# Rescheduling the sync and GpSimd streams of `chain_pass`: store of gathered edge rows, bias adds and indirect gathers

A Trainium2 kernel in raw Bass, reviewed for correctness before it was run.

## The reference

~~~python
import numpy as np
import jax
import jax.numpy as jnp
def _softmax(x, axis=-1):
    return jax.nn.softmax(x, axis=axis)
def _gelu(x):
    return jax.nn.gelu(x, approximate=True)
def _silu(x):
    return jax.nn.silu(x)
def _sigmoid(x):
    return jax.nn.sigmoid(x)
def _layernorm(x, axis=-1, eps=1e-05):
    m = jnp.mean(x, axis=axis, keepdims=True)
    v = jnp.var(x, axis=axis, keepdims=True)
    return (x - m) / jnp.sqrt(v + eps)
def _scatter_add(tgt, idx, src, axis=0):
    return tgt.at[idx].add(src)
def _segment_sum(src, seg, n):
    return jax.ops.segment_sum(src, seg, n)
kernel_name = 'mk_gnn_resnorm_d4_gnn_r64_15e35f'
def setup_inputs(seed: int=0):
    np.random.seed(seed)
    _w = jnp.asarray
    def _rec_inputs():
        import jax
        import jax.numpy as jnp
        _gk = jax.random.key(seed)
        x = -0.0003713 + 1 * jax.random.normal(jax.random.fold_in(_gk, 1), (100000, 128), jnp.float32)
        src = jax.random.randint(jax.random.fold_in(_gk, 2), (25000,), 0, 100000, jnp.int32)
        dst = jax.random.randint(jax.random.fold_in(_gk, 3), (25000,), 0, 100000, jnp.int32)
        _o = jnp.argsort(dst, stable=True)
        src = src[_o]
        dst = dst[_o]
        edge_weight = jax.random.uniform(jax.random.fold_in(_gk, 14), (25000,), jnp.float32, 0.0, 1)
        return (x, src, dst, edge_weight)
    x, src, dst, edge_weight = _rec_inputs()
    def _L0_gnn_setup():
        import jax, jax.numpy as jnp
        import numpy as np
        N_NODES = 100000
        N_EDGES = 9375
        DIM = 128
        key = jax.random.key(seed)
        ks = jax.random.split(key, 7)
        scale = 1.0 / np.sqrt(DIM)
        h = jax.random.normal(ks[0], (N_NODES, DIM), dtype=jnp.float32)
        edges = jax.random.randint(ks[1], (2, N_EDGES), 0, N_NODES, dtype=jnp.int32)
        Wq = jax.random.normal(ks[2], (DIM, DIM), dtype=jnp.float32) * scale
        Wk = jax.random.normal(ks[3], (DIM, DIM), dtype=jnp.float32) * scale
        Wv = jax.random.normal(ks[4], (DIM, DIM), dtype=jnp.float32) * scale
        Wp = jax.random.normal(ks[5], (DIM, DIM), dtype=jnp.float32) * scale
        bp = jnp.zeros((DIM,), dtype=jnp.float32)
        return {'h': h, 'edges': edges, 'Wq': Wq, 'Wk': Wk, 'Wv': Wv, 'Wp': Wp, 'bp': bp}
    _L0_gnn_all = _L0_gnn_setup()
    _L0_gnn_in = {k: v for k, v in _L0_gnn_all.items() if k in ('Wq', 'Wk', 'Wv', 'Wp', 'bp')}
    del _L0_gnn_all
    def _L1_gnn_setup():
        import jax, jax.numpy as jnp
        import numpy as np
        N, E, D = (100000, 500000, 128)
        key = jax.random.key(seed)
        ks = jax.random.split(key, 8)
        s = 1.0 / np.sqrt(D)
        return {'node_feat': jax.random.normal(ks[0], (N, D), dtype=jnp.float32), 'edge_index': jax.random.randint(ks[1], (2, E), 0, N, dtype=jnp.int64), 'W_edge': jax.random.normal(ks[2], (2 * D, D), dtype=jnp.float32) * s, 'b_edge': jnp.zeros((D,), dtype=jnp.float32), 'W1': jax.random.normal(ks[3], (D, D), dtype=jnp.float32) * s, 'b1': jnp.zeros((D,), dtype=jnp.float32), 'W2': jax.random.normal(ks[4], (D, D), dtype=jnp.float32) * s, 'b2': jnp.zeros((D,), dtype=jnp.float32), 'eps': jnp.zeros((1,), dtype=jnp.float32)}
    _L1_gnn_all = _L1_gnn_setup()
    _L1_gnn_in = {k: v for k, v in _L1_gnn_all.items() if k in ('W_edge', 'b_edge', 'W1', 'b1', 'W2', 'b2', 'eps')}
    del _L1_gnn_all
    def _L2_gnn_setup():
        import jax, jax.numpy as jnp
        import numpy as np
        N_NODES = 50000
        N_EDGES = 25000
        D = 128
        def _degree_norm(idx, n_nodes, dtype):
            deg = jax.ops.segment_sum(jnp.ones((idx.shape[0],), dtype=dtype), idx, num_segments=n_nodes)
            return jax.lax.rsqrt(jnp.maximum(deg, 1.0))
        def _graph_conv(h, e_weight, src, dst, W, b, out_norm, in_norm):
            feat_src = h * out_norm[:, None]
            msg = feat_src[src] * e_weight[:, None]
            agg = jax.ops.segment_sum(msg, dst, num_segments=h.shape[0])
            agg = agg * in_norm[:, None]
            return jax.nn.relu(agg @ W + b)
        key = jax.random.key(seed)
        ks = jax.random.split(key, 6)
        x = jax.random.normal(ks[0], (N_NODES, D), dtype=jnp.float32)
        e_weight = jax.random.uniform(ks[1], (N_EDGES,), dtype=jnp.float32)
        src = jax.random.randint(ks[2], (N_EDGES,), 0, N_NODES)
        dst = jax.random.randint(ks[3], (N_EDGES,), 0, N_NODES)
        scale = 1.0 / np.sqrt(D)
        W1 = jax.random.normal(ks[4], (D, D), dtype=jnp.float32) * scale
        W2 = jax.random.normal(ks[5], (D, D), dtype=jnp.float32) * scale
        b1 = jnp.zeros((D,), dtype=jnp.float32)
        b2 = jnp.zeros((D,), dtype=jnp.float32)
        return {'x': x, 'e_weight': e_weight, 'src': src, 'dst': dst, 'W1': W1, 'b1': b1, 'W2': W2, 'b2': b2}
    _L2_gnn_all = _L2_gnn_setup()
    _L2_gnn_in = {k: v for k, v in _L2_gnn_all.items() if k in ('W1', 'b1', 'W2', 'b2')}
    del _L2_gnn_all
    def _L3_gnn_setup():
        import jax, jax.numpy as jnp
        import numpy as np
        N_NODES = 100000
        N_EDGES = 25000
        D_IN = 128
        UNITS = 16
        HEADS = 8
        key = jax.random.key(seed)
        k1, k2, k3, k4, k5 = jax.random.split(key, 5)
        x = jax.random.normal(k1, (N_NODES, D_IN), dtype=jnp.float32)
        edges = jax.random.randint(k2, (N_EDGES, 2), 0, N_NODES, dtype=jnp.int64)
        kernel = jax.random.normal(k3, (D_IN, UNITS * HEADS), dtype=jnp.float32) * (2.0 / (D_IN + UNITS * HEADS)) ** 0.5
        ka1 = jax.random.normal(k4, (1, HEADS, UNITS), dtype=jnp.float32) * 0.1
        ka2 = jax.random.normal(k5, (1, HEADS, UNITS), dtype=jnp.float32) * 0.1
        bias = jnp.zeros((UNITS * HEADS,), dtype=jnp.float32)
        return {'x': x, 'edges': edges, 'kernel': kernel, 'ka1': ka1, 'ka2': ka2, 'bias': bias}
    _L3_gnn_all = _L3_gnn_setup()
    _L3_gnn_in = {k: v for k, v in _L3_gnn_all.items() if k in ('kernel', 'ka1', 'ka2', 'bias')}
    del _L3_gnn_all
    return {'x': x, 'src': src, 'dst': dst, 'edge_weight': edge_weight, 'L0_gnn_Wq': _L0_gnn_in['Wq'], 'L0_gnn_Wk': _L0_gnn_in['Wk'], 'L0_gnn_Wv': _L0_gnn_in['Wv'], 'L0_gnn_Wp': _L0_gnn_in['Wp'], 'L0_gnn_bp': _L0_gnn_in['bp'], 'L1_gnn_W_edge': _L1_gnn_in['W_edge'], 'L1_gnn_b_edge': _L1_gnn_in['b_edge'], 'L1_gnn_W1': _L1_gnn_in['W1'], 'L1_gnn_b1': _L1_gnn_in['b1'], 'L1_gnn_W2': _L1_gnn_in['W2'], 'L1_gnn_b2': _L1_gnn_in['b2'], 'L1_gnn_eps': _L1_gnn_in['eps'], 'L2_gnn_W1': _L2_gnn_in['W1'], 'L2_gnn_b1': _L2_gnn_in['b1'], 'L2_gnn_W2': _L2_gnn_in['W2'], 'L2_gnn_b2': _L2_gnn_in['b2'], 'L3_gnn_kernel': _L3_gnn_in['kernel'], 'L3_gnn_ka1': _L3_gnn_in['ka1'], 'L3_gnn_ka2': _L3_gnn_in['ka2'], 'L3_gnn_bias': _L3_gnn_in['bias']}
def reference(x, src, dst, edge_weight, L0_gnn_Wq, L0_gnn_Wk, L0_gnn_Wv, L0_gnn_Wp, L0_gnn_bp, L1_gnn_W_edge, L1_gnn_b_edge, L1_gnn_W1, L1_gnn_b1, L1_gnn_W2, L1_gnn_b2, L1_gnn_eps, L2_gnn_W1, L2_gnn_b1, L2_gnn_W2, L2_gnn_b2, L3_gnn_kernel, L3_gnn_ka1, L3_gnn_ka2, L3_gnn_bias):
    import jax
    import jax.numpy as jnp
    def _L0_gnn_ref(h, edges, Wq, Wk, Wv, Wp, bp):
        import jax, jax.numpy as jnp
        import numpy as np
        N_NODES = 100000
        N_EDGES = 9375
        DIM = 128
        src, dst = (edges[0], edges[1])
        N, d = h.shape
        q = h @ Wq.T
        k = h @ Wk.T
        v = h @ Wv.T
        scores = jnp.sum(q[dst] * k[src], axis=1) / jnp.sqrt(jnp.asarray(d, h.dtype))
        max_per_dst = jax.ops.segment_max(scores, dst, num_segments=N)
        exp = jnp.exp(jnp.clip(scores - max_per_dst[dst], -50.0, 50.0))
        sum_per_dst = jax.ops.segment_sum(exp, dst, num_segments=N)
        alpha = exp / (sum_per_dst[dst] + 1e-09)
        alpha = jnp.nan_to_num(alpha, nan=0.0, posinf=0.0, neginf=0.0)
        agg = jax.ops.segment_sum(v[src] * alpha[:, None], dst, num_segments=N)
        return jax.nn.relu(agg @ Wp.T + bp + h)
    def _L1_gnn_ref(node_feat, edge_index, W_edge, b_edge, W1, b1, W2, b2, eps):
        import jax, jax.numpy as jnp
        import numpy as np
        N, E, D = (100000, 500000, 128)
        n_nodes = node_feat.shape[0]
        src, dst = (edge_index[0], edge_index[1])
        h_src = node_feat[src]
        h_dst = node_feat[dst]
        edge_emb = jnp.concatenate([h_src, h_dst], axis=1)
        m = jax.nn.relu(edge_emb @ W_edge + b_edge)
        neigh = jax.ops.segment_sum(m, dst, num_segments=n_nodes)
        rst = (1.0 + eps[0]) * node_feat + neigh
        out = jax.nn.relu(rst @ W1 + b1) @ W2 + b2
        return out
    def _L2_gnn_ref(x, e_weight, src, dst, W1, b1, W2, b2):
        import jax, jax.numpy as jnp
        import numpy as np
        N_NODES = 50000
        N_EDGES = 25000
        D = 128
        def _degree_norm(idx, n_nodes, dtype):
            deg = jax.ops.segment_sum(jnp.ones((idx.shape[0],), dtype=dtype), idx, num_segments=n_nodes)
            return jax.lax.rsqrt(jnp.maximum(deg, 1.0))
        def _graph_conv(h, e_weight, src, dst, W, b, out_norm, in_norm):
            feat_src = h * out_norm[:, None]
            msg = feat_src[src] * e_weight[:, None]
            agg = jax.ops.segment_sum(msg, dst, num_segments=h.shape[0])
            agg = agg * in_norm[:, None]
            return jax.nn.relu(agg @ W + b)
        n = x.shape[0]
        out_norm = _degree_norm(src, n, x.dtype)
        in_norm = _degree_norm(dst, n, x.dtype)
        h = x
        for W, b in ((W1, b1), (W2, b2)):
            h_nxt = _graph_conv(h, e_weight, src, dst, W, b, out_norm, in_norm)
            h = h_nxt + h
        return h
    def _L3_gnn_ref(x, edges, kernel, ka1, ka2, bias):
        import jax, jax.numpy as jnp
        import numpy as np
        N_NODES = 100000
        N_EDGES = 25000
        D_IN = 128
        UNITS = 16
        HEADS = 8
        n = x.shape[0]
        src = edges[:, 0]
        tgt = edges[:, 1]
        xp = (x @ kernel).reshape(n, HEADS, UNITS)
        f_t = jnp.sum(xp * ka1, axis=-1)
        f_s = jnp.sum(xp * ka2, axis=-1)
        scores = jax.nn.leaky_relu(f_t[tgt] + f_s[src], negative_slope=0.2)
        seg_max = jax.ops.segment_max(scores, tgt, num_segments=n)
        scores = jnp.exp(scores - seg_max[tgt])
        denom = jax.ops.segment_sum(scores, tgt, num_segments=n) + 1e-07
        scores = scores / denom[tgt]
        out = jax.ops.segment_sum(scores[:, :, None] * xp[src], tgt, num_segments=n)
        out = out.reshape(n, HEADS * UNITS)
        return jax.nn.elu(out + bias)
    edge_index = jnp.stack([src, dst])
    edge_index_t = jnp.stack([src, dst], axis=1)
    x = _layernorm(x + _L0_gnn_ref(x, edge_index, L0_gnn_Wq, L0_gnn_Wk, L0_gnn_Wv, L0_gnn_Wp, L0_gnn_bp), axis=-1)
    x = _layernorm(x + _L1_gnn_ref(x, edge_index, L1_gnn_W_edge, L1_gnn_b_edge, L1_gnn_W1, L1_gnn_b1, L1_gnn_W2, L1_gnn_b2, L1_gnn_eps), axis=-1)
    x = _layernorm(x + _L2_gnn_ref(x, edge_weight, src, dst, L2_gnn_W1, L2_gnn_b1, L2_gnn_W2, L2_gnn_b2), axis=-1)
    x = _layernorm(x + _L3_gnn_ref(x, edge_index_t, L3_gnn_kernel, L3_gnn_ka1, L3_gnn_ka2, L3_gnn_bias), axis=-1)
    return x
_drawn_inputs = setup_inputs
def setup_inputs(seed=0):
    import zlib
    import numpy as np
    out = dict(_drawn_inputs(seed))
    spreads = {'L0_gnn_bp': (0.0, 0.1),
     'L1_gnn_b_edge': (0.0, 0.536),
     'L1_gnn_b1': (0.0, 0.1),
     'L1_gnn_b2': (0.0, 0.1),
     'L2_gnn_b1': (0.0, 0.282),
     'L2_gnn_b2': (0.0, 0.307),
     'L3_gnn_bias': (0.0, 0.1)}
    factors = {'L0_gnn_Wq': 2.853, 'L0_gnn_Wk': 2.912, 'L3_gnn_ka1': 8.0, 'L3_gnn_ka2': 4.138}
    for name, (base, spread) in spreads.items():
        noise = np.random.default_rng([zlib.crc32(name.encode()), seed]).standard_normal(out[name].shape)
        drawn = base * np.exp(spread * noise) if base else spread * noise
        out[name] = jnp.asarray(drawn.astype(out[name].dtype))
    for name, factor in factors.items():
        out[name] = (out[name] * factor).astype(out[name].dtype)
    return out
~~~

## The kernel before

This version passed the check below.

Parts that the change does not touch are left out, as marked.

~~~python
from contextlib import ExitStack, contextmanager
import numpy as np
import concourse.bass as bass
from concourse import mybir
F32 = mybir.dt.float32
BF16 = mybir.dt.bfloat16
I32 = mybir.dt.int32
ALU = mybir.AluOpType
ACT = mybir.ActivationFunctionType
D = 128
T = 4
CH = T * D
UT = 8
DENSE_P = 125
HEADS = 8
UNITS = D // HEADS
TABLE_W = 1024
NO_NODE = 1 << 17
FIRST, LAST, DEGREE = 0, 1, 2
EPS = 1e-5
LOW = -1e30
def padded_slots(n_edges):
    return -(-n_edges // (2 * CH)) * 2 * CH
@contextmanager
def stage(nc, tag, single=(), paired=(), bufs=2):
    s = {n: nc.alloc_semaphore(f"{tag}_{n}") for n in single}
    s.update({n: [nc.alloc_semaphore(f"{tag}_{n}{b}") for b in range(bufs)] for n in paired})
# ... lines 28 to 33 left out
def gnn_kernel(nc, n_nodes, n_edges, args, out):
# ... lines 35 to 41 left out
    def scratch(name, shape, dt=F32):
        return nc.dram_tensor(name, shape, dt, kind="Internal").ap()
# ... lines 44 to 51 left out
    with ExitStack() as ctx:
        def sb(name, shape, dt=F32):
            return ctx.enter_context(nc.sbuf_tensor(name, shape, dt))
# ... lines 55 to 67 left out
        k.conv_c = sb("conv_c", [D, CH])
        k.conv_c1 = sb("conv_c1", [D, CH])
        k.elu_c = sb("elu_c", [D, CH])
        k.neg_half = sb("neg_half", [D, T])
# ... lines 72 to 83 left out
CONSTANTS = [
# ... lines 85 to 89 left out
def hold(eng, s, sem, value):
    eng.wait_ge(sem, value)
    eng.sem_inc(s["held"])
def chunk(ap, c):
    return ap.rearrange("(c t p) f -> c p t f", t=T, p=D)[bass.ds(c, 1)].rearrange("a p t f -> (a p) t f")
def columns(ap, c):
# ... lines 96 to 98 left out
def prepare_weights(k):
    nc, c = k.nc, k.c
    with stage(nc, "w", ["loaded", "zeroed", "block", "product", "copied", "relu", "conv", "low", "exp", "high"]) as s, ExitStack() as ctx:
        ps = [ctx.enter_context(nc.psum_tensor(f"w_ps{n}", [D, D], F32)) for n in range(4)]
        blocks = ctx.enter_context(nc.sbuf_tensor("w_blocks", [D, 2, D], F32))
        low = ctx.enter_context(nc.sbuf_tensor("w_low", [D, CH], F32))
        relu2 = ctx.enter_context(nc.sbuf_tensor("w_relu2", [D, CH], F32))
# ... lines 106 to 120 left out
        def _(dve):
# ... lines 122 to 127 left out
            dve.memset(k.eps_quarter[:], EPS / 4)
            dve.tensor_scalar(k.conv_c1[:], c["b_conv1"][:], 0.0, None, ALU.max).then_inc(s["relu"], 1)
            dve.tensor_scalar(relu2[:], c["b_conv2"][:], 0.0, None, ALU.max).then_inc(s["relu"], 1)
            dve.tensor_scalar(low[:], c["b_3"][:], 0.0, None, ALU.min).then_inc(s["low"], 1)
            dve.wait_ge(s["relu"], 2)
            dve.tensor_tensor(k.conv_c[:], k.conv_c1[:], relu2[:], ALU.add).then_inc(s["conv"], 1)
            dve.wait_ge(s["exp"], 1)
            dve.wait_ge(s["conv"], 1)
# ... lines 136 to 145 left out
def prepare_graph(k):
    nc = k.nc
    A, W = k.table_a, TABLE_W
    half = W // 2
    with stage(nc, "h", ["held", "loaded", "split", "float", "iota", "cleared", "hot", "counted", "count_in", "ranks", "total", "offset", "offset_sb", "ended", "absent", "filled", "table"]) as s, ExitStack() as ctx:
        def sb(name, shape, dt=F32):
            return ctx.enter_context(nc.sbuf_tensor(f"h_{name}", shape, dt))
# ... lines 153 to 166 left out
        ps = [[ctx.enter_context(nc.psum_tensor(f"h_ps{g}{h}", [D, half], F32)) for h in (0, 1)] for g in (0, 1)]
        ps_off = ctx.enter_context(nc.psum_tensor("h_off", [D, 1], F32))
# ... lines 169 to 242 left out
    with stage(nc, "m", ["held", "same", "counted", "degree", "loaded_ix", "skip", "start"], ["loaded"]) as s, ExitStack() as ctx:
        def sb(name, shape, dt=F32):
            return ctx.enter_context(nc.sbuf_tensor(f"m_{name}", shape, dt))
# ... lines 246 to 250 left out
        ps = ctx.enter_context(nc.psum_tensor("m_ps", [D, k.tiles], F32))
# ... lines 252 to 254 left out
        def _(sp):
            def load(i, b):
                src = dst_ext[bass.ds((2 * i + b) * CH, CH + 1)] if not isinstance(i, int) else dst_ext[(2 * i + b) * CH:(2 * i + b + 1) * CH + 1]
                sp.dma_start(dst[:, b], src.partition_broadcast(D)).then_inc(s["loaded"][b], 16)
            sp.dma_start(nxt[:, 0], k.args["dst_cols"]).then_inc(s["loaded_ix"], 16)
# ... lines 260 to 322 left out
LN = ["stats_ready", "moments_ready", "var_eps_ready", "rstd_ready"]
def wait_count(eng, sem, value):
    if not isinstance(value, int) or value > 0:
        eng.wait_ge(sem, value)
BUFS = 4
# ... lines 328 to 355 left out
def hold_count(eng, s, sem, value):
    if not isinstance(value, int) or value > 0:
        hold(eng, s, sem, value)
def uses(pair):
# ... lines 360 to 375 left out
def chain_pass(k, tag, P, tiles, source, final):
    nc, c = k.nc, k.c
    keep = final is None
    norms = 3 if keep else 4
    units = tiles // UT
    half = UT // 2
    W = half * P
    stored = ["stored_x1", "stored_x2", "stored_h1", "stored_x3"] if keep else ["stored_out"]
    single = ["held", "u_ready", "t_ready", "x1_ready", "x1T_ready", "rstT_ready", "hidden_ready", "hT_ready", "z_ready",
              "x2_ready", "h1_ready", "t2_ready", "x3_ready", "out_ready",
              "index_ready", "found", "kept_found", "gathered_rows", "stored_rows"]
    per_norm = [f"{n}{m}" for m in range(norms) for n in ("stats", "joined", "squared", "variance", "root", "inverse", "scale")]
    with stage(nc, tag, single + per_norm, ["loaded"] + stored) as s, ExitStack() as ctx:
        def sb(name, shape, dt=F32):
            return ctx.enter_context(nc.sbuf_tensor(f"{tag}_{name}", shape, dt))
        names = ["x", "u", "t", "x1", "t2", "x3"] + (["x2", "h1"] if keep else ["out"])
        rows = {n: sb(n, [D, 2, UT, D]) for n in names}
        stats = sb("stats", [D, 2, norms, UT, 6])
        small = {n: sb(n, [D, 2, norms, UT]) for n in ("diff", "sum", "both", "square", "both32", "var", "sd", "r", "shift")}
        rstT, hT = sb("rstT", [D, 2, 2, W]), sb("hT", [D, 2, 2, W])
        psT = [[ctx.enter_context(nc.psum_tensor(f"{tag}_psT{b}{h}", [D, CH], F32)) for h in (0, 1)] for b in (0, 1)]
        psO = [[ctx.enter_context(nc.psum_tensor(f"{tag}_psO{b}{h}", [D, CH], F32)) for h in (0, 1)] for b in (0, 1)]
        if not keep:
            index = sb("index", [D, 2, T], I32)
            ends = sb("ends", [D, 2, T, D])
            found = sb("found", [D, T, 4], I32)
        chunks = k.slots // CH
        def view(ap, g):
            if keep:
                v = ap.rearrange("(g t p) f -> g p t f", p=P, t=UT)
            else:
                v = ap.rearrange("(g p t) f -> g p t f", p=P, t=UT)
            return v[bass.ds(g, 1)].rearrange("a p t f -> (a p) t f")
        def R(name, b):
            return rows[name][0:P, b]
        def V(name, n, b):
            return small[name][0:P, b, n]
        def per_row(ap):
            return ap[0:P, 0:D].unsqueeze(1).to_broadcast([P, UT, D])
        def z_tile(b, t):
            return psO[b][t // half][0:P, (t % half) * D:(t % half + 1) * D]
        def turns(engine, turn):
            pairs, odd = units // 2, units % 2
            turn(0, (0, 1), ())
            turn(1, (0, 1), (0, 1))
            with engine.Fori(2, pairs) as i:
                turn(i, (0, 1), (0, 1))
            if odd:
                turn(pairs, (0,), (0, 1))
                turn(pairs + 1, (), (0,))
            else:
                turn(pairs, (), (0, 1))
        block = ctx.enter_context(nc.Block())
        @block.sync
        def _(sp):
            def load(i, b):
                sp.dma_start(R("x", b), view(source, 2 * i + b)).then_inc(s["loaded"][b], 16)
            def store(i, b, ready, name, sem, to):
                hold(sp, s, s[ready], 2 * i + b + 1)
                sp.dma_start(view(to, 2 * i + b), R(name, b)).then_inc(s[sem][b], 16)
            pairs, odd = units // 2, units % 2
            def turn(i, front, back, more=(0, 1)):
                for b in more:
                    hold(sp, s, s["t_ready"], 2 * i + b + 1)
                    load(i + 1, b)
                if keep:
                    for b in back:
                        store(i - 1, b, "x2_ready", "x2", "stored_x2", k.s[2])
                        store(i - 1, b, "h1_ready", "h1", "stored_h1", k.sh)
                    for b in front:
                        store(i, b, "x1_ready", "x1", "stored_x1", k.s[1])
                for b in back:
                    if keep:
                        store(i - 1, b, "x3_ready", "x3", "stored_x3", k.s[3])
                    else:
                        store(i - 1, b, "out_ready", "out", "stored_out", final)
                if not keep and (not isinstance(i, int) or i < chunks):
                    hold(sp, s, s["gathered_rows"], 32 * T * (i + 1))
                    sp.dma_start(chunk(k.s[0], i), ends[:, 0]).then_inc(s["stored_rows"], 16)
                    sp.dma_start(chunk(k.d[0], i), ends[:, 1]).then_inc(s["stored_rows"], 16)
            for b in (0, 1):
                load(0, b)
            turn(0, (0, 1), ())
            with sp.Fori(1, pairs - 1) as i:
                turn(i, (0, 1), (0, 1))
            turn(pairs - 1, (0, 1), (0, 1), more=(0,) if odd else ())
            if odd:
                turn(pairs, (0,), (0, 1), more=())
                turn(pairs + 1, (), (0,), more=())
            else:
                turn(pairs, (), (0, 1), more=())
            if not keep:
                sp.wait_ge(s["stored_rows"], 32 * chunks)
            for n in stored:
                sp.wait_ge(s[n][0], 16 * (pairs + odd))
                sp.wait_ge(s[n][1], 16 * pairs)
        @block.vector
        def _(dve):
            def statistics(j, b, n, tile):
                for t in range(UT):
                    last = dve.bn_stats(stats[0:P, b, n, t], tile(t))
                last.then_inc(s[f"stats{n}"], 1)
            def inverse(j, b, n, shift):
                dve.wait_ge(s[f"root{n}"], 2 * j + b + 1)
                dve.reciprocal(V("r", n, b), V("sd", n, b)).then_inc(s[f"inverse{n}"], 1)
                dve.wait_ge(s[f"inverse{n}"], 2 * j + b + 1)
                if shift:
                    dve.scalar_tensor_tensor(V("shift", n, b), V("sum", n, b), -0.5, V("r", n, b), ALU.mult, ALU.mult).then_inc(s[f"scale{n}"], 1)
            def turn(i, front, back):
                j = i - 1
                for b in front:
                    dve.wait_ge(s["u_ready"], 2 * i + b + 1)
                    wait_count(dve, s["x1_ready"], 2 * j + b + 1)
                    dve.scalar_tensor_tensor(R("t", b), R("u", b), 0.0, R("x", b), ALU.max, ALU.add).then_inc(s["t_ready"], 1)
                    dve.wait_ge(s["t_ready"], 2 * i + b + 1)
                    statistics(i, b, 0, lambda t: rows["t"][0:P, b, t])
                for b in back:
                    dve.wait_ge(s["z_ready"], 2 * j + b + 1)
                    statistics(j, b, 1, lambda t: z_tile(b, t))
                for b in (0, 1):
                    if b in front:
                        inverse(i, b, 0, True)
                    if keep and b in back:
                        inverse(j, b, 1, True)
                for b in back:
                    if keep:
                        dve.wait_ge(s["x2_ready"], 2 * j + b + 1)
                        last = dve.scalar_tensor_tensor(R("t2", b), R("x2", b), 2.0, per_row(k.conv_c), ALU.mult, ALU.add)
                    else:
                        inverse(j, b, 1, False)
# ... lines 506 to 509 left out
                    dve.wait_ge(s["t2_ready"], 2 * j + b + 1)
                    statistics(j, b, 2, lambda t: rows["t2"][0:P, b, t])
                for b in back:
                    inverse(j, b, 2, keep)
                    if keep:
                        continue
                    wait_count(dve, s["out_ready"], 2 * (j - 1) + b + 1)
# ... lines 517 to 520 left out
                    dve.wait_ge(s["x3_ready"], 2 * j + b + 1)
                    statistics(j, b, 3, lambda t: rows["x3"][0:P, b, t])
                if not keep:
                    for b in back:
                        inverse(j, b, 3, True)
            turns(dve, turn)
        @block.gpsimd
        def _(pool):
            def add_bias(i, b):
                hold(pool, s, s["loaded"][b], 16 * (i + 1))
                if not isinstance(i, int) or i > 0:
                    hold(pool, s, s["t_ready"], 2 * (i - 1) + b + 1)
                pool.tensor_tensor(R("u", b), R("x", b), per_row(c["b_p"]), ALU.add).then_inc(s["u_ready"], 1)
            def variance(j, b, n, need_sum):
                st = stats[0:P, b, n]
                at = 2 * j + b + 1
                hold(pool, s, s[f"stats{n}"], at)
                if need_sum:
                    pool.tensor_tensor(V("sum", n, b), st[:, :, 1], st[:, :, 4], ALU.add)
                pool.tensor_tensor(V("diff", n, b), st[:, :, 1], st[:, :, 4], ALU.subtract)
                pool.tensor_tensor(V("both", n, b), st[:, :, 2], st[:, :, 5], ALU.add).then_inc(s[f"joined{n}"], 1)
                hold(pool, s, s[f"joined{n}"], at)
                pool.tensor_tensor(V("square", n, b), V("diff", n, b), V("diff", n, b), ALU.mult)
                pool.tensor_scalar(V("both32", n, b), V("both", n, b), 1.0 / 32, None, ALU.mult).then_inc(s[f"squared{n}"], 1)
                hold(pool, s, s[f"squared{n}"], at)
                pool.tensor_tensor(V("var", n, b), V("square", n, b), V("both32", n, b), ALU.add).then_inc(s[f"variance{n}"], 1)
            def start_gathers(i):
                if not isinstance(i, int) or i > 0:
                    hold(pool, s, s["found"], 16 * T * i)
                    hold(pool, s, s["stored_rows"], 32 * i)
                pool.tensor_copy(index[:, 0], k.src_ix[:, bass.ds(i * T, T)])
                pool.tensor_copy(index[:, 1], k.dst_ix[:, bass.ds(i * T, T)]).then_inc(s["index_ready"], 1)
                hold(pool, s, s["index_ready"], i + 1)
            def gather_tile(i, e, t):
                pool.indirect_dma_start(out=ends[:, e, t], out_offset=None, in_=k.args["x"],
                                        in_offset=bass.IndirectOffsetOnAxis(ap=index[:, e, t:t + 1], axis=0),
                                        bounds_check=k.n_nodes - 1, oob_is_err=False).then_inc(s["gathered_rows"], 16)
            def find_tile(i, t):
                pool.indirect_dma_start(out=found[:, t], out_offset=None, in_=k.table,
                                        in_offset=bass.IndirectOffsetOnAxis(ap=index[:, 0, t:t + 1], axis=0),
                                        bounds_check=k.table_a * TABLE_W - 1, oob_is_err=False).then_inc(s["found"], 16)
            def keep_found(i):
                hold(pool, s, s["found"], 16 * T * (i + 1))
                pool.tensor_copy(k.found[:, bass.ds(i * T, T)], found[:]).then_inc(s["kept_found"], 1)
            def turn(i, front, back, more=(0, 1)):
                j = i - 1
                gathers = not keep and (not isinstance(i, int) or i < chunks)
                for b in front:
                    variance(i, b, 0, True)
                if gathers:
                    start_gathers(i)
                    for t in range(T):
                        find_tile(i, t)
                for b in back:
                    variance(j, b, 1, keep)
                for b in (0, 1):
                    if b in more:
                        add_bias(i + 1, b)
                    if b in back:
                        if keep:
                            hold(pool, s, s["x2_ready"], 2 * j + b + 1)
                            if not isinstance(j, int) or j > 0:
                                hold(pool, s, s["stored_h1"][b], 16 * j)
                            pool.tensor_tensor(R("h1", b), R("x2", b), per_row(k.conv_c1), ALU.add).then_inc(s["h1_ready"], 1)
                        variance(j, b, 2, keep)
                    if gathers:
                        for e in (0, 1):
                            gather_tile(i, e, b)
                for b in (0, 1):
                    if b in back and not keep:
                        variance(j, b, 3, True)
                    if gathers:
                        for e in (0, 1):
                            gather_tile(i, e, 2 + b)
                if gathers:
                    keep_found(i)
            pairs, odd = units // 2, units % 2
            for b in (0, 1):
                add_bias(0, b)
            turn(0, (0, 1), ())
            turn(1, (0, 1), (0, 1))
            with pool.Fori(2, pairs - 1) as i:
                turn(i, (0, 1), (0, 1))
            turn(pairs - 1, (0, 1), (0, 1), more=(0,) if odd else ())
            if odd:
                turn(pairs, (0,), (0, 1), more=())
                turn(pairs + 1, (), (0,), more=())
            else:
                turn(pairs, (), (0, 1), more=())
        @block.scalar
        def _(act):
            def root(j, b, n):
                act.wait_ge(s[f"variance{n}"], 2 * j + b + 1)
                halved = n == 1 and not keep
                act.activation(V("sd", n, b), V("var", n, b), ACT.Sqrt, bias=(k.eps_quarter if halved else k.eps_ln)[0:P, 0:1],
                               scale=1.0 / 16 if halved else 0.25).then_inc(s[f"root{n}"], 1)
            def apply(j, b, n, name, tile, ready):
                act.wait_ge(s[f"scale{n}"], 2 * j + b + 1)
                for t in range(UT):
                    last = act.activation(rows[name][0:P, b, t], tile(t), ACT.Identity, bias=V("shift", n, b)[:, t:t + 1],
                                          scale=V("r", n, b)[:, t:t + 1])
                last.then_inc(s[ready], 1)
            def turn(i, front, back):
                j = i - 1
                for b in front:
                    root(i, b, 0)
                for b in back:
                    root(j, b, 1)
                for b in (0, 1):
                    if b in front:
                        wait_count(act, s["z_ready"], 2 * j + b + 1)
                        if keep:
                            wait_count(act, s["stored_x1"][b], 16 * i)
                        apply(i, b, 0, "x1", lambda t: rows["t"][0:P, b, t], "x1_ready")
                    if keep and b in back:
                        wait_count(act, s["stored_x2"][b], 16 * j)
                        wait_count(act, s["t2_ready"], 2 * (j - 1) + b + 1)
                        wait_count(act, s["h1_ready"], 2 * (j - 1) + b + 1)
                        apply(j, b, 1, "x2", lambda t: z_tile(b, t), "x2_ready")
                for b in (0, 1):
                    if b in front:
# ... lines 642 to 647 left out
                for b in (0, 1):
                    if b in front:
# ... lines 650 to 652 left out
                        last.then_inc(s["hT_ready"], 1)
                    if b in back and not keep:
                        root(j, b, 3)
                for b in back:
                    if keep:
                        wait_count(act, s["stored_x3"][b], 16 * j)
                        apply(j, b, 2, "x3", lambda t: rows["t2"][0:P, b, t], "x3_ready")
                    else:
                        wait_count(act, s["stored_out"][b], 16 * j)
                        apply(j, b, 3, "out", lambda t: rows["x3"][0:P, b, t], "out_ready")
            turns(act, turn)
        @block.tensor
        def _(pe):
            def turn(i, front, back):
# ... lines 667 to 677 left out
                for b in front:
                    wait_count(pe, s["x2_ready" if keep else "t2_ready"], 2 * j + b + 1)
                    for h in (0, 1):
                        pe.matmul(psO[b][h][0:P], c["ones"][0:1, 0:P], c["b_2"][0:1, :], start=True, stop=False, skip_group_check=True)
# ... lines 682 to 689 left out
def attention0_scores(k):
# ... lines 691 to 694 left out
    with stage(nc, "a0", single, ["loaded", "stored_T"]) as s, ExitStack() as ctx:
        def sb(name, shape, dt=F32):
            return ctx.enter_context(nc.sbuf_tensor(f"a0_{name}", shape, dt))
        def bank(name):
            return [ctx.enter_context(nc.psum_tensor(f"a0_{name}{b}", [D, CH], F32)) for b in (0, 1)]
# ... lines 700 to 712 left out
        def _(sp):
            def load(i, b):
                sp.dma_start(src[:, b], chunk(k.s[0], 2 * i + b)).then_inc(s["loaded"][b], 16)
                sp.dma_start(dst[:, b], chunk(k.d[0], 2 * i + b)).then_inc(s["loaded"][b], 16)
            def body(i, more):
                for b in (0, 1):
                    if more:
                        hold(sp, s, s["rowsT_ready"], 2 * i + b + 1)
                        load(i + 1, b)
# ... lines 722 to 790 left out
def attention0_sum(k):
# ... lines 792 to 796 left out
    with stage(nc, "b0", single, ["loaded", "loaded_x", "stored"], BUFS) as s, ExitStack() as ctx:
        def sb(name, shape, dt=F32):
            return ctx.enter_context(nc.sbuf_tensor(f"b0_{name}", shape, dt))
        def bank(name, n=CH):
            return [ctx.enter_context(nc.psum_tensor(f"b0_{name}{b}", [D, n], F32)) for b in range(BUFS)]
# ... lines 802 to 816 left out
        def _(sp):
# ... lines 818 to 822 left out
            def turn(loading, gathering, front, back, older):
                for b in (0, 1):
                    if front:
                        hold_count(sp, s, s["t_ready"], front.before().at(b))
                        sp.dma_start(x[:, front.buf(b)], chunk(k.d[0], q(front, b))).then_inc(s["loaded_x"][front.buf(b)], 16)
                for b in (0, 1):
                    if older:
                        hold(sp, s, s["x1_ready"], older.at(b))
                        sp.dma_start(chunk(k.d[1], q(older, b)), x1[:, older.buf(b)]).then_inc(s["stored"][older.buf(b)], 16)
                for b in (0, 1):
                    if loading:
# ... lines 834 to 909 left out
        def _(dve):
# ... lines 911 to 916 left out
            def turn(loading, gathering, front, back, older):
# ... lines 918 to 933 left out
                if front:
# ... lines 935 to 941 left out
                    for b in both:
                        j = front.buf(b)
                        dve.wait_ge(s["shifted_ready"], front.at(b))
                        dve.tensor_scalar(clipped[:, j], shifted[:, j], -50.0, 50.0, ALU.max, ALU.min).then_inc(s["clipped_ready"], 1)
                if back:
                    for b in both:
# ... lines 948 to 970 left out
def edge_mlp(k):
    nc, c = k.nc, k.c
    pairs = k.pairs
    single = ["held", "start", "index_ready", "rowsT_ready", "srcT_ready", "firstrow_ready", "dstheld_ready", "biased_ready",
              "message_ready", "relu_ready", "sum_ready", "rst_ready", "hidden_ready", "hT_ready", "z_ready", "x2_ready"] + LN
    with stage(nc, "l1", single, ["loaded_s", "loaded_d", "gathered", "stored"], BUFS) as s, ExitStack() as ctx:
        def sb(name, shape, dt=F32):
            return ctx.enter_context(nc.sbuf_tensor(f"l1_{name}", shape, dt))
        def bank(name):
            return [ctx.enter_context(nc.psum_tensor(f"l1_{name}{b}", [D, CH], F32)) for b in range(BUFS)]
        index = sb("index", [D, BUFS, T], I32)
        src, dst, x2 = (sb(n, [D, BUFS, T, D]) for n in ("src", "dst", "x2"))
        srcT, firstrow, dstheld, biased, message, neigh, rst, hT = (
            sb(n, [D, BUFS, CH]) for n in ("srcT", "firstrow", "dstheld", "biased", "message", "neigh", "rst", "hT"))
# ... lines 985 to 990 left out
        def _(sp):
            def load(pair, b):
                j = pair.buf(b)
                sp.dma_start(src[:, j], chunk(k.s[1], pair.n(b))).then_inc(s["loaded_s"][j], 16)
                sp.dma_start(dst[:, j], chunk(k.d[1], pair.n(b))).then_inc(s["loaded_d"][j], 16)
            def turn(loading, gathering, front, back, older):
                for b in (0, 1):
# ... lines 998 to 1000 left out
                for b in (0, 1):
                    if back:
                        hold(sp, s, s["x2_ready"], back.at(b))
                        sp.dma_start(chunk(k.d[2], back.n(b)), x2[:, back.buf(b)]).then_inc(s["stored"][back.buf(b)], 16)
            for parity in (0, 1):
                for b in (0, 1):
# ... lines 1007 to 1011 left out
        def _(pool):
            def gather(pair, b):
                gather_rows(pool, s, index, k.found[:, :, FIRST], pair.n(b), src, k.d[1], k.slots - 1, pair, b)
            def turn(loading, gathering, front, back, older):
                for b in (0, 1):
                    if gathering:
                        gather(gathering, b)
                    if back:
                        j = back.buf(b)
                        rstd(pool, s, k, D, mv[:, j], var_eps[:, j], r[:, j], back.n(b))
            for b in (0, 1):
                gather(Pair(0, 0), b)
            turns(pool, pairs, turn)
        @block.tensor
        def _(pe):
            def turn(loading, gathering, front, back, older):
                if front:
                    for b in (0, 1):
                        j = front.buf(b)
                        wait_count(pe, s["x2_ready"], front.before().at(b))
                        pe.wait_ge(s["gathered"][j], 16 * T * uses(front))
                        pe.wait_ge(s["loaded_d"][j], 16 * uses(front))
# ... lines 1034 to 1085 left out
        def _(dve):
# ... lines 1087 to 1093 left out
            def turn(loading, gathering, front, back, older):
# ... lines 1095 to 1110 left out
                for b in (0, 1):
# ... lines 1112 to 1117 left out
                    if back:
                        j = back.buf(b)
                        dve.wait_ge(s["rstd_ready"], back.at(b))
                        wait_count(dve, s["stored"][j], 16 * uses_before(back))
                        normalise(dve, x2[:, j], z(j), mv[:, j], r[:, j]).then_inc(s["x2_ready"], 1)
                    if front:
                        j = front.buf(b)
# ... lines 1125 to 1127 left out
def convolution(k, tag, own, table, residual, weight, bias, out):
    nc, c = k.nc, k.c
    pairs = k.pairs
    ends = residual is not None
    single = ["held", "start", "index_ready", "weighted_ready", "rowsT_ready", "sum_ready", "product_ready", "scaled_ready", "u_ready",
              "h_ready", "t_ready", "out_ready"] + LN
    with stage(nc, tag, single, ["loaded_s", "loaded_d", "gathered", "stored"], BUFS) as s, ExitStack() as ctx:
        def sb(name, shape, dt=F32):
            return ctx.enter_context(nc.sbuf_tensor(f"{tag}_{name}", shape, dt))
        def bank(name):
            return [ctx.enter_context(nc.psum_tensor(f"{tag}_{name}{b}", [D, CH], F32)) for b in range(BUFS)]
# ... lines 1139 to 1144 left out
        psS, psA = bank("psS"), bank("psA")
        final, final_ready, used = (x3, "out_ready", "t_ready") if ends else (h, "h_ready", "h_ready")
        n_d = 2 if ends else 1
        block = ctx.enter_context(nc.Block())
        @block.sync
        def _(sp):
            def load_src(pair, b):
                j = pair.buf(b)
                sp.dma_start(src[:, j], chunk(own, pair.n(b))).then_inc(s["loaded_s"][j], 16)
            def load_dst(pair, b):
                j = pair.buf(b)
                sp.dma_start(dst[:, j], chunk(table, pair.n(b))).then_inc(s["loaded_d"][j], 16)
                if ends:
                    sp.dma_start(res[:, j], chunk(residual, pair.n(b))).then_inc(s["loaded_d"][j], 16)
            def turn(loading, gathering, front, back, older):
                for b in (0, 1):
# ... lines 1161 to 1167 left out
                for b in (0, 1):
                    if back:
                        hold(sp, s, s[final_ready], back.at(b))
                        sp.dma_start(chunk(out, back.n(b)), final[:, back.buf(b)]).then_inc(s["stored"][back.buf(b)], 16)
            for b in (0, 1):
                load_src(Pair(0, 0), b)
# ... lines 1174 to 1180 left out
        def _(pool):
            def gather(pair, b):
                gather_rows(pool, s, index, k.found[:, :, LAST], pair.n(b), src, table, k.slots - 1, pair, b)
            def turn(loading, gathering, front, back, older):
                for b in (0, 1):
                    if gathering:
                        gather(gathering, b)
                    if back and ends:
                        j = back.buf(b)
                        rstd(pool, s, k, D, mv[:, j], var_eps[:, j], r[:, j], back.n(b))
            for b in (0, 1):
                gather(Pair(0, 0), b)
            turns(pool, pairs, turn)
        @block.scalar
# ... lines 1195 to 1231 left out
        def _(dve):
            dve.memset(agg[:, BUFS - 1, CH - 1:CH], 0.0).then_inc(s["start"], 1)
            dve.wait_ge(s["start"], 1)
            def turn(loading, gathering, front, back, older):
# ... lines 1236 to 1240 left out
                if back:
                    for b in (0, 1):
                        j = back.buf(b)
                        dve.wait_ge(s["u_ready"], back.at(b))
                        dve.wait_ge(s["loaded_d"][j], 16 * n_d * uses(back))
                        if not ends:
                            wait_count(dve, s["stored"][j], 16 * uses_before(back))
                        dve.scalar_tensor_tensor(flat(h, j), flat(u, j), 0.0, flat(dst, j), ALU.max, ALU.add).then_inc(s["h_ready"], 1)
                if back and ends:
                    for b in (0, 1):
                        j = back.buf(b)
# ... lines 1252 to 1257 left out
                for b in (0, 1):
                    if front:
# ... lines 1260 to 1262 left out
                        dve.tensor_tensor_scan(agg[:, j], k.same[:, bass.ds(front.n(b) * CH, CH)], psS[j][:], agg[:, previous(j), CH - 1:CH],
                                               ALU.mult, ALU.add).then_inc(s["sum_ready"], 1)
                if back and ends:
                    for b in (0, 1):
                        j = back.buf(b)
# ... lines 1268 to 1271 left out
def attention3_scores(k):
# ... lines 1273 to 1276 left out
    with stage(nc, "a3", single, ["loaded_s", "loaded_d", "gathered", "stored_value", "stored"], BUFS) as s, ExitStack() as ctx:
        def sb(name, shape, dt=F32):
            return ctx.enter_context(nc.sbuf_tensor(f"a3_{name}", shape, dt))
        def bank(name):
            return [ctx.enter_context(nc.psum_tensor(f"a3_{name}{b}", [D, CH], F32)) for b in range(BUFS)]
# ... lines 1282 to 1292 left out
        def _(sp):
            def load(pair, b):
                j = pair.buf(b)
                sp.dma_start(src[:, j], chunk(k.s[3], q(pair, b))).then_inc(s["loaded_s"][j], 16)
                sp.dma_start(dst[:, j], chunk(k.d[3], q(pair, b))).then_inc(s["loaded_d"][j], 16)
            def turn(loading, gathering, front, back, older):
                for b in (0, 1):
# ... lines 1300 to 1318 left out
        def _(pool):
            def gather(pair, b):
                gather_rows(pool, s, index, k.found[:, :, LAST], q(pair, b), src, k.d[3], k.slots - 1, pair, b)
            def turn(loading, gathering, front, back, older):
# ... lines 1323 to 1424 left out
def attention3_sum(k):
# ... lines 1426 to 1430 left out
    with stage(nc, "b3", single, ["loaded", "loaded_x", "scattered"], BUFS) as s, ExitStack() as ctx:
        def sb(name, shape, dt=F32):
            return ctx.enter_context(nc.sbuf_tensor(f"b3_{name}", shape, dt))
        def bank(name, n=CH):
            return [ctx.enter_context(nc.psum_tensor(f"b3_{name}{b}", [D, n], F32)) for b in range(BUFS)]
# ... lines 1436 to 1448 left out
        def _(sp):
# ... lines 1450 to 1454 left out
            def turn(loading, gathering, front, back, older):
                for b in (0, 1):
                    if front:
                        hold_count(sp, s, s["pos_ready"], front.before().at(b))
                        sp.dma_start(x[:, front.buf(b)], chunk(k.d[3], front.n(b))).then_inc(s["loaded_x"][front.buf(b)], 16)
                for b in (0, 1):
                    if loading:
# ... lines 1462 to 1611 left out
def launch_arrays(inputs, n_nodes, n_edges):
# ... lines 1613 to 1618 left out
    def rows(a):
        return np.ascontiguousarray(np.tile(a[None, :], (D, T)))
# ... lines 1621 to 1647 left out
def build(nc, arrays, n_nodes, n_edges):
    args = {n: nc.dram_tensor(f"in_{n}", v.shape, mybir.dt.from_np(v.dtype), kind="ExternalInput").ap() for n, v in arrays.items()}
    out = nc.dram_tensor("out", (n_nodes, D), F32, kind="ExternalOutput").ap()
# ... lines 1651 to 1661 left out
~~~

## The change

The dense pass also gathers the edge end rows and table entries for one chunk of edges per turn. The change lets the sync queue store a chunk's gathered rows one turn later, right after the next loads, so that it no longer waits on fresh gathers at the end of a turn. On GpSimd the bias adds for the next units move earlier. The twelve indirect gathers of a turn become a list that is issued a few at a time between the variance computations.

~~~diff
--- before.py
+++ after.py
@@ -437,8 +437,12 @@
             def turn(i, front, back, more=(0, 1)):
                 for b in more:
                     hold(sp, s, s["t_ready"], 2 * i + b + 1)
                     load(i + 1, b)
+                if not keep and (not isinstance(i, int) or 0 < i <= chunks):
+                    hold(sp, s, s["gathered_rows"], 32 * T * i)
+                    sp.dma_start(chunk(k.s[0], i - 1), ends[:, 0]).then_inc(s["stored_rows"], 16)
+                    sp.dma_start(chunk(k.d[0], i - 1), ends[:, 1]).then_inc(s["stored_rows"], 16)
                 if keep:
                     for b in back:
                         store(i - 1, b, "x2_ready", "x2", "stored_x2", k.s[2])
                         store(i - 1, b, "h1_ready", "h1", "stored_h1", k.sh)
@@ -448,12 +452,8 @@
                     if keep:
                         store(i - 1, b, "x3_ready", "x3", "stored_x3", k.s[3])
                     else:
                         store(i - 1, b, "out_ready", "out", "stored_out", final)
-                if not keep and (not isinstance(i, int) or i < chunks):
-                    hold(sp, s, s["gathered_rows"], 32 * T * (i + 1))
-                    sp.dma_start(chunk(k.s[0], i), ends[:, 0]).then_inc(s["stored_rows"], 16)
-                    sp.dma_start(chunk(k.d[0], i), ends[:, 1]).then_inc(s["stored_rows"], 16)
             for b in (0, 1):
                 load(0, b)
             turn(0, (0, 1), ())
             with sp.Fori(1, pairs - 1) as i:
@@ -563,37 +563,41 @@
                 hold(pool, s, s["found"], 16 * T * (i + 1))
                 pool.tensor_copy(k.found[:, bass.ds(i * T, T)], found[:]).then_inc(s["kept_found"], 1)
             def turn(i, front, back, more=(0, 1)):
                 j = i - 1
-                gathers = not keep and (not isinstance(i, int) or i < chunks)
+                gathers = []
+                if not keep and (not isinstance(i, int) or i < chunks):
+                    gathers = [lambda t=t: find_tile(i, t) for t in range(T)]
+                    gathers += [lambda e=e, t=t: gather_tile(i, e, t) for t in range(T) for e in (0, 1)]
+                def gather(n):
+                    for _ in range(min(n, len(gathers))):
+                        gathers.pop(0)()
+                any_gathers = bool(gathers)
+                if 0 in more:
+                    add_bias(i + 1, 0)
                 for b in front:
                     variance(i, b, 0, True)
-                if gathers:
+                if any_gathers:
                     start_gathers(i)
-                    for t in range(T):
-                        find_tile(i, t)
                 for b in back:
                     variance(j, b, 1, keep)
-                for b in (0, 1):
-                    if b in more:
-                        add_bias(i + 1, b)
-                    if b in back:
-                        if keep:
-                            hold(pool, s, s["x2_ready"], 2 * j + b + 1)
-                            if not isinstance(j, int) or j > 0:
-                                hold(pool, s, s["stored_h1"][b], 16 * j)
-                            pool.tensor_tensor(R("h1", b), R("x2", b), per_row(k.conv_c1), ALU.add).then_inc(s["h1_ready"], 1)
-                        variance(j, b, 2, keep)
-                    if gathers:
-                        for e in (0, 1):
-                            gather_tile(i, e, b)
-                for b in (0, 1):
-                    if b in back and not keep:
+                if 1 in more:
+                    add_bias(i + 1, 1)
+                gather(1)
+                for b in back:
+                    if keep:
+                        hold(pool, s, s["x2_ready"], 2 * j + b + 1)
+                        if not isinstance(j, int) or j > 0:
+                            hold(pool, s, s["stored_h1"][b], 16 * j)
+                        pool.tensor_tensor(R("h1", b), R("x2", b), per_row(k.conv_c1), ALU.add).then_inc(s["h1_ready"], 1)
+                    variance(j, b, 2, keep)
+                    gather(2)
+                for b in back:
+                    if not keep:
                         variance(j, b, 3, True)
-                    if gathers:
-                        for e in (0, 1):
-                            gather_tile(i, e, 2 + b)
-                if gathers:
+                    gather(2)
+                gather(3 * T)
+                if any_gathers:
                     keep_found(i)
             pairs, odd = units // 2, units % 2
             for b in (0, 1):
                 add_bias(0, b)
~~~

## The check

The check is the build for the chip, then a run in the instruction-level simulator with its race detector on. The run must end, and the outputs must be finite and agree with the reference within bounds. The ways it can end:

A. it passes
B. a data race: two accesses to the same memory (SBUF, PSUM or DRAM) that nothing orders, a PSUM bank conflict among them
C. a semaphore race: a wait that different increments can meet, or an increment or clear that is not ordered with a wait and can change what the wait sees
D. deadlock or hang: instructions wait on each other for ever, whether the build finds the cycle, the simulator stops, or the run times out
E. NaN or inf turns up in an output or on the way
F. wrong values: finite, but they differ from the reference by more than the check allows
G. a read of memory that was never written or still holds another tile's data, or an access out of bounds
H. the build refuses the kernel: no space, an operand or instruction that the hardware rules do not allow, or a check of the builder such as low-precision accumulation
I. the chip stops the program with an error

## The review, before the run

**Sizes.** Padding 25000 edges gives 25600 slots, so `chunks` is 50. The dense pass at 125 rows per tile has 800 tiles, 100 units, `pairs = 50` and `odd = 0`. The slot pass with `keep` has 200 tiles, 25 units, `pairs = 12` and `odd = 1`.

**Trip counts of the moved store.** GpSimd gathers for turns 0, 1, 2..48 and 49; turn 50 fails `i < chunks`. That is 50 chunks.
- Sync skips turn 0 through `0 < i`. The loop `Fori(1, pairs - 1)` stores chunks 0..47, turn 49 stores 48, and turn 50 passes `i <= chunks` and stores 49.
- That is 50 pairs of stores, or 1600 increments, which meets `sp.wait_ge(s["stored_rows"], 32 * chunks)`.
- `chunk(k.s[0], i - 1)` stays within 0..49.

**`gathered_rows`.** Eight `gather_tile` calls per turn add 128, which is `32 * T`. Sync in turn i waits for `32 * T * i`, exactly chunks 0..i-1. No gather of turn i can add to it early, because `start_gathers(i)` first holds `stored_rows` at `32 * i`. The value therefore means that every issued gather has landed.

**`ends` and `index` reuse.** `ends` is rewritten only after that same hold, so the stores have finished reading it. `index` is rewritten after `found >= 16 * T * i` and after `stored_rows`. The latter covers the row gathers through sync's wait on `gathered_rows`.

**`found`.** Four finds per turn add 64. `keep_found(i)` waits for `16 * T * (i + 1)`. The next turn's finds still come after that copy, later own-engine waits and the `index_ready` hold, as before.

**The deferred list.** It holds 4 finds and 8 gathers, which equals `3 * T`. The first `gather(1)` stands after `start_gathers`. The final `gather(3 * T)` drains the remainder, including in turn 0, where `back` is empty. The lambdas bind `t` and `e` by default argument, and `i` is the argument of the same call. With `keep` the list is empty and every call does nothing.

**Cycle through the earlier bias add.** `add_bias(i + 1, 0)` now opens the turn. It needs `t_ready` at 2i+1 and the load of unit 2i+2.
- That `t` needs `u_ready` 2i+1, set by GpSimd in turn i-1, and `x1_ready` of turn i-1.
- The load opens sync's turn i. Sync's turn i-1 ends on `out_ready`, or on `x3_ready` with `keep`, for unit pair i-2. Those depend on variances issued in GpSimd turn i-1.
- Nothing reaches forward into GpSimd turn i. In turn 0 the bias adds for pair 0 precede the turn, so `t_ready` 1 can be met.

**Cycle through the later store.** `start_gathers(i)` waits on sync's turn-i store. That store needs `t_ready` up to 2i+2 and the gathers of turn i-1. VectorE makes both `t` tiles at the head of its turn from bias adds of GpSimd turn i-1. The loads precede the store in sync, so the load that `add_bias(i + 1, 1)` needs is not caught behind it. The output stores follow it, but their waits concern work that GpSimd reaches once `stored_rows` rises.

**`u` and `x`.** `add_bias` carries its own holds on `loaded[b]` and `t_ready`, so moving it loses no ordering. `x` is reloaded only after `t_ready`, which follows `u_ready`.

**Variance, `h1` and statistics.** The variances keep their relative order and their own holds. `h1` still holds `x2_ready` and `stored_h1`. Small buffers such as `sum` and `var` remain ordered through VectorE's next statistics.

**Odd tail.** For `keep`, turn 11 has `more=(0,)`, so it adds the bias for unit 24 only. Turns 12 and 13 add none. This matches the loads.

**Build and numerics.** No shape, dtype, PSUM bank or arithmetic changes. The loop index expression `i - 1` already served the output stores.

**Least trusted place.** The three-way hand-off of `ends` and `index` between `start_gathers`, the gathers and the sync store deserves the least trust, because it now spans a turn boundary. The counts above close it.

Chances: A 93%, B 2%, C 1%, D 2%, E 0.3%, F 0.7%, G 0.3%, H 0.5%, I 0.2%.

Forecast: A

## The result

The version passed the check.

## Which parts matter

Each of these was run through the same check:

- the change without its part at lines 441 to 441 (from `if keep:`) of the kernel before: deadlocked ("DeadlockException: Deadlock detected! / simulate(): machine quiescent with 54 timeline(s) still parked — deadlock: /   core 0 I-1160: parked on SemWait { wait: SyncWait { sync_type: semaphore, id: 118, ant_name: Some("dense_stored_rows"), wait_mode: sem_ge_imm, wait_value: Some(32), wait_reg: None }, receive_overhead_ns: 8 }")
- the change without its part at lines 452 to 455 (from `if not keep and (not isinstance(i, int) or i < chunks):`) of the kernel before: failed with a data race ("RaceCondition: Single-core race (core 0) / WRITE(s0) without proper synchronization with prior op WRITE(s0) that updates dense_stored_rows to 16, but this WRITE only waited on dense_stored_rows >= 0. Both are SDMA packets (numbered per (queue, engine) ring, over the whole run, in the order their producers registered them): prior is packets on HWDGE queue of SP (qSPDynamicHW) engines 0,1,2,3,4,5,6,7,8,9,10,11,12,13,14,15 (#91 on engine 0); current is packets on HWDGE queue of SP (qSPDynamicHW) engines 0,1,2,3,4,5,6,7,8,9,10,11,12,13,14,15 (#95 on engine 0")
- the change without its part at lines 567 to 595 (from `gathers = not keep and (not isinstance(i, int) or i < chunks)`) of the kernel before: passed the check

## Why

**What the runs with a part left out decide.** The two sync edits belong together.

Without the inserted store, the old one is already deleted, so nothing raises `stored_rows`. The simulator stopped with a wait on `dense_stored_rows` for 32. In the printed code that value belongs to `hold(pool, s, s["stored_rows"], 32 * i)` in `start_gathers` at i = 1. The waiter has no producer at all, so this is not a cycle between two engines.

Without the deletion, sync stores chunk 0 at the end of turn 0 and again early in turn 1. Sync does not wait on `stored_rows` between them. The detector reported a write of `s0` after a write of `s0` that "updates dense_stored_rows to 16", while the second write had only waited for 0. This fits those two stores.

Without the GpSimd part the kernel passed. The moved store therefore works with the old gather order, and the new GpSimd order is not needed for correctness. The full version shows that it does no harm either. The new GpSimd order with the old store was not run.

**The place of the moved store.** In sync turn i the code order is: both loads, the store of chunk i-1, the output stores. In GpSimd turn i it is: `add_bias(i + 1, 0)`, the norm-0 variances, `start_gathers(i)`, then the variances of pair i-1.

`start_gathers(i)` waits for the store. The store waits for `gathered_rows` at `32 * T * i`, and the last of those gathers was issued in GpSimd turn i-1 by `gather(3 * T)`. The loads before it wait on `t_ready` up to 2i+2, which rests on bias adds also issued in GpSimd turn i-1. So nothing ahead of the store needs GpSimd to get past `start_gathers(i)`.

A small slip would have broken this. Suppose the store of chunk i-1 stood after the output stores of turn i. Those wait for `out_ready` of pair i-1, which needs `variance(j, b, 3, True)`, placed after `start_gathers(i)` in GpSimd turn i. Sync would wait for GpSimd and GpSimd for sync. This was not run.

**The counts.** From the printed constants there are 50 chunks and 50 pairs of dense units. The calls that set them are left out.
- GpSimd gathers in turns 0 to 49, and sync stores in turns 1 to 50. The bound `0 < i <= chunks` is what lets turn 50 store chunk 49.
- With `<`, `stored_rows` would end at 1568, and `sp.wait_ge(s["stored_rows"], 32 * chunks)` would wait for 1600 for ever (not run).

**`ends` across the turn boundary.** Sync reads `ends` in turn i. The gathers of turn i overwrite it only after `start_gathers(i)` has seen both stores of every earlier chunk. Since no gather of turn i can be issued before that hold, `gathered_rows` cannot reach its threshold through newer gathers.

**The deferred list.** Four finds and eight gathers make `3 * T` entries, so the last call drains the list even in turn 0, where `back` is empty. The defaults `t=t` and `e=e` fix each entry's tile. Without `t=t`, all four finds would use tile 3 and three tiles of `found` would not be filled (not run).

**Not settled.** No run shown measures time, so the gain from the new schedule is not shown.

## On a chip

The next turn's `find_tile` overwrites `found` after `keep_found` has read it on the same engine; no printed line waits on `kept_found`, so that order rests on GpSimd's queue and the later `index_ready` hold. The Trainium skill's "GPSIMD Engine Reference" says that consecutive Pool instructions are no barrier between the eight cores, but also that a core starts the next instruction when it has finished its share of the one before, and that an instruction completes when all eight cores are done. The increment of the index copy, which follows `keep_found` on every core, therefore covers the reads of `keep_found`. The change leaves this order as it was. Nothing shown covers a chip run, nor whether the schedule is faster.

## The review in hindsight

The forecast was right. The deciding step was the paragraph on the later store: it noted that "The loads precede the store in sync" and that the output stores follow it and wait on work that GpSimd reaches "once `stored_rows` rises". For a store of chunk i-1 in turn i, standing ahead of the output stores is what avoids a cycle with `start_gathers`.

The trip count also held up. It used turn 50 to store chunk 49 and matched 1600 increments to the final wait. The two failed partial runs agree with the review's account of `stored_rows`: one waits for the increments that nobody makes, and the other writes a chunk twice.

One line is loose. For `found`, the review relies on "later own-engine waits and the `index_ready` hold, as before" without saying why a hold on a later copy covers the earlier `keep_found`. The conclusion stood in the simulator, and the missing reason is the one given under On a chip.

## What to carry to other kernels

When a store moves from the end of one turn to the start of the next, treat the insertion, the deletion and the shifted index as one edit. Here leaving out the insertion deadlocked and leaving out the deletion raced. Recount the first and last turns against the final wait. Then list each engine's waits in code order within the turn and check that nothing ahead of the moved store needs the other engine to get past its own wait on that store.
